# A change to a kernel

A Trainium2 kernel in raw Bass. Each change is traced through the code before it is run; then its result is given, and at the end why.

## The inputs

The reference program's inputs, by name, type and shape:

~~~text
L0_attn_x: float32 [8, 512, 256]
L0_attn_Wq: float32 [256, 256]
L0_attn_bq: float32 [256]
L0_attn_Wk: float32 [256, 256]
L0_attn_bk: float32 [256]
L0_attn_Wv: float32 [256, 256]
L0_attn_bv: float32 [256]
L0_attn_Wo: float32 [256, 256]
L0_attn_bo: float32 [256]
L0_ffn_w_gate: int32 [768, 256]
L0_ffn_w_up: int32 [768, 256]
L0_ffn_w_down: int32 [256, 768]
L1_attn_Wq: float32 [1024, 256]
L1_attn_Wk: float32 [1024, 256]
L1_attn_Wv: float32 [1024, 256]
L1_attn_Wo: float32 [256, 1024]
L1_ffn_W_r: float32 [256, 256]
L1_ffn_W_k: float32 [256, 256]
L1_ffn_W_v: float32 [256, 256]
L1_ffn_mu_r: float32 [256]
L1_ffn_mu_k: float32 [256]
~~~

## The kernel

This version passes the check below. Parts that the changes do not touch are left out, as marked.

~~~python
import numpy as np
import concourse.bass as bass
from concourse import mybir
from contextlib import ExitStack
F32 = mybir.dt.float32
F32R = mybir.dt.float32r
I32 = mybir.dt.int32
BF16 = mybir.dt.bfloat16
ALU = mybir.AluOpType
ACT = mybir.ActivationFunctionType
BATCH, T, D = 8, 512, 256
P = 128
NT = T // P
# ... lines 14 to 24 left out
NP1 = H1 // 2
# ... lines 26 to 31 left out
    def __init__(self, sem, per, before=0):
        self.sem, self.per, self.before = sem, per, before
    def at(self, i, n):
        return i * self.per + n + self.before
class Ring:
    def __init__(self, banks, full, free, before=0):
        self.banks, self.full, self.free = banks, full, free
        full.before, free.before = before, before + len(banks)
    def bank(self, n):
        return self.banks[n % len(self.banks)]
# ... lines 42 to 57 left out
def hold(nc, holder, ones):
    nc.gpsimd.tensor_tensor(holder, ones[:, 0:1], ones[:, 1:2], ALU.mult)
# ... lines 60 to 77 left out
class Weights:
# ... lines 79 to 90 left out
    def high(self, act, n):
        act.wait_ge(self.loaded[n % self.slots], 16 * (n // self.slots + 1))
        self.nc.scalar.activation(self.plan[n][1], self.raw(n), ACT.Copy).then_inc(self.high_done, 1)
# ... lines 94 to 97 left out
class Norm:
# ... lines 99 to 124 left out
    def apply(self, out, src, t):
        return self.nc.vector.tensor_scalar(out, src, self.mv[:, t, 0:1], self.rstd[:, t:t + 1],
                                            ALU.subtract, ALU.mult)
# ... lines 128 to 138 left out
def phase1(nc, block, ctx, memory, a, x_mid, tok, banks, ident, expo):
    def sb(name, shape, dt=F32):
        return memory.enter_context(nc.sbuf_tensor("l0_" + name, shape, dt))
    def sbr(name, shape, dt=F32):
        return memory.enter_context(nc.sbuf_tensor("l0_" + name, shape, dt, side="right"))
# ... lines 144 to 148 left out
    wo = [sbr("wo" + s, [P, NC, D], F32R) for s in ("_hi", "_lo")]
    wgu = [sbr("wgu" + s, [P, NC, 2 * HID], F32R) for s in ("_hi", "_lo")]
    wd = [sbr("wd" + s, [P, NM, D], F32R) for s in ("_hi", "_lo")]
    b_qkv = sb("b_qkv", [P, 3 * D])
    b_o = sbr("b_o", [P, D])
# ... lines 154 to 168 left out
    att = sbr("att", [P, NT, D])
    yT = [sbr("yT" + s, [P, NC, T], F32R) for s in ("_hi", "_lo")]
    xn = sbr("xn", [P, NT, D])
    x1 = sbr("x1", [P, NT, D])
    gated = sbr("gated", [P, 2, T])
    hid = sbr("hid", [P, 2, T])
# ... lines 175 to 178 left out
    norm_f = Norm(nc, sbr, sig, expo, "f", 3)
    with nc.sbuf_tensor("l0_staging", [P, 2 * NM, T], F32, side="right") as raw:
        pass
    hT = [sbr("hT" + s, [P, NM, T], F32R) for s in ("_hi", "_lo")]
# ... lines 183 to 204 left out
    for step in range(4):
        for j in range(4):
            scores = [("score", 2 * (step - 1) + j - 2, u) for u in range(UNITS)] if j >= 2 and step >= 1 else []
            heads += [("max", 4 * step + j)]
            heads += scores[0:3]
            heads += [("maxT", step - 1)] if j == 0 and step >= 1 else []
            heads += fill[4 * step + j]
            heads += [("pv", step - 2)] if j == 1 and step >= 2 else []
            heads += [("outT", step - 2)] if j == 3 and step >= 2 else []
            heads += scores[3:5]
    last = [[("score", p, u) for u in range(UNITS)] for p in (6, 7)]
    heads += [("maxT", 3), ("x_stats",), ("down", 0), ("pv", 2), ("x_norm",)]
    heads += last[0][0:3] + [("down", 1), ("outT", 2)] + last[0][3:5] + last[1][0:3] + [("down", 2)] + last[1][3:5]
    heads += [("down", 3), ("x2_stats",), ("pv", 3), ("outT", 3)]
# ... lines 219 to 221 left out
    order = front + heads + [("x_T", t) for t in range(NT)] + [("x2_norm",), ("loaded",)]
    ffn = {"att_T", "o", "o_stats", "o_norm", "x1_stats", "x1_norm", "x1_T", "gate", "up", "gated", "hidden", "hidden_parts", "down", "x2_stats", "x2_norm"}
    first = {"x_stats", "x_norm", "x_T"}
    loading = {"load", "loaded"}
    attention = {name for name, *_ in order} - ffn - first - loading
    def run(pieces, stages):
        for name, *k in order:
# ... lines 229 to 240 left out
    for name, *k in order:
        if name in ("x_T", "pv", "outT"):
# ... lines 243 to 256 left out
    ring_d = Ring(banks[0:3], sig("d_full", len(du)), sig("d_free", len(du)), before=NT)
# ... lines 258 to 301 left out
    def _(sp):
# ... lines 303 to 312 left out
        def next_x(i):
            sp.wait_ge(ring_d.full.sem, ring_d.arrived(i - 1, du["x_T", NT - 1]))
# ... lines 315 to 337 left out
    def _(pool):
# ... lines 339 to 355 left out
        def bias(i, t):
# ... lines 357 to 361 left out
            for e in range(2):
                s = sin[:, t, 8 * e:8 * e + 8].unsqueeze(1).broadcast_to([P, 2 * H0, 8])
                nc.gpsimd.tensor_tensor(r[:, :, e, :], x[:, :, 1 - e, :], s, ALU.mult).then_inc(rot_ready.sem, 1)
# ... lines 365 to 390 left out
    def _(act):
# ... lines 392 to 398 left out
        nc.scalar.activation(identr[:], ident[:], ACT.Copy).then_inc(identr_ready, 1)
        for b in range(len(ring_s.banks)):
            nc.scalar.activation(act_holder[:, b:b + 1], expo[:, 0:1], ACT.Copy).then_inc(ring_s.free.sem, 1)
        def x_T(i, t):
            n = du["x_T", t]
            act.wait_ge(ring_d.full.sem, ring_d.arrived(i - 1, n))
            nc.scalar.activation(xT[0][:, :, t * P:(t + 1) * P],
                                 ring_d.bank(n)[:, 0:NC * P].rearrange("p (c q) -> p c q", c=NC),
                                 ACT.Copy).then_inc(xT_hi.sem, 1)
        def qk(i, t):
            n = su["qk", t]
            act.wait_ge(ring_s.full.sem, ring_s.arrived(i, n))
            nc.scalar.activation(qkb[:, t, :], ring_s.bank(n), ACT.Copy).then_inc(ring_s.free.sem, 1)
        def v(i, b):
            n = su["v", b]
            act.wait_ge(ring_s.full.sem, ring_s.arrived(i, n))
            nc.scalar.activation(v0[:, 2 * b:2 * b + 2, :, 0:HD0].rearrange("p t h r -> p (t h) r"),
                                 ring_s.bank(n).rearrange("p (h r) -> p h r", r=HD0), ACT.Copy).then_inc(ring_s.free.sem, 1)
        def parts(i, t):
# ... lines 418 to 420 left out
            for k, (stack, step) in enumerate(((stackq, 2), (stackk, 1))):
                st = stack[:, t % 2, :].rearrange("p (h s r) -> p h s r", s=ROW0 // HD0, r=HD0)
                full = rop[:, t, k * D:(k + 1) * D].rearrange("p (h r) -> p h r", r=HD0)
                nc.scalar.activation(st[:, :, 0:step + 1:step, :],
                                     full.unsqueeze(2).broadcast_to([P, H0, 2, HD0]),
                                     ACT.Copy).then_inc(stack_hi.sem, 1)
        def stack(i, t):
            for k, dst in (("q", qT), ("k", kT)):
                for half in range(2):
                    n = su["stack", t, k, half]
                    act.wait_ge(ring_s.full.sem, ring_s.arrived(i, n))
                    nc.scalar.activation(dst[:, 4 * half:4 * half + 4, t * P:(t + 1) * P],
                                         ring_s.bank(n).rearrange("p (a b) -> p a b", b=P),
                                         ACT.Copy).then_inc(ring_s.free.sem, 1)
        def row_max(i, g):
            n = su["maxT", g]
            act.wait_ge(ring_s.full.sem, ring_s.arrived(i, n))
            nc.scalar.activation(maxT[:, g % 2, :], ring_s.bank(n)[0:4, :], ACT.Copy,
                                 scale=-1.0).then_inc(ring_s.free.sem, 1)
        def score(i, p, u):
            if u == 0 and p >= PSLOTS:
                act.wait_ge(ring_d.full.sem, ring_d.arrived(i, du["pv", (p - PSLOTS) // 2]))
# ... lines 443 to 446 left out
        def y_T(name):
            def high(i, c):
                n = eu[name, c]
                act.wait_ge(ring_e.full.sem, ring_e.arrived(i, n))
                nc.scalar.activation(yT[0][:, c, :], ring_e.bank(n), ACT.Copy).then_inc(yT_hi.sem, 1)
            return high
        def hidden_high(i, m):
            act.wait_ge(ring_e.free.sem, ring_e.free.at(i, eu["up", m] + 1))
            nc.scalar.activation(hT[0][:, m, :], hid[:, m % 2, :], ACT.Copy).then_inc(hid_hi.sem, 1)
# ... lines 456 to 462 left out
        program(act, {"load": lambda i, n: weights.high(act, n), "x_T": x_T, "qk": qk, "v": v, "parts": parts, "stack": stack, "maxT": row_max, "score": score,
                      "att_T": y_T("att_T"), "x1_T": y_T("x1_T"), "gate": gate, "hidden_parts": hidden_high})
    @block.vector
    def _(dve):
# ... lines 467 to 481 left out
        def x_T(i, t):
            n = du["x_T", t]
# ... lines 484 to 487 left out
        def bias(i, t):
# ... lines 489 to 492 left out
            nc.vector.tensor_tensor(rop[:, t, :].rearrange("p (h r) -> p h r", r=HD0),
                                    qkb[:, t, :].rearrange("p (h r) -> p h r", r=HD0),
                                    c16, ALU.mult).then_inc(rope_cos.sem, 1)
# ... lines 496 to 512 left out
        def pv(i, g):
            n = du["pv", g]
            dve.wait_ge(ring_d.full.sem, ring_d.arrived(i, n))
            nc.vector.tensor_copy(outT[:], ring_d.bank(n)).then_inc(ring_d.free.sem, 1)
        def out_T(i, g):
# ... lines 518 to 520 left out
            nc.vector.reciprocal(rden[:].unsqueeze(3), view[:, :, :, HD0:HD0 + 1]).then_inc(rden_ready.sem, 1)
            dve.wait_ge(rden_ready.sem, rden_ready.at(i, g + 1))
            dst = att[:, :, 64 * g:64 * g + 64].rearrange("p t (j r) -> p t j r", r=HD0)
            nc.vector.tensor_tensor(dst, view[:, :, :, 0:HD0], rden[:].unsqueeze(3).broadcast_to([P, NT, 4, HD0]),
                                    ALU.mult).then_inc(ring_d.free.sem, 1)
# ... lines 526 to 556 left out
        def gate(i, m):
            dve.wait_ge(th_ready.sem, th_ready.at(i, m + 1))
            nc.vector.scalar_tensor_tensor(out=gated[:, m % 2, :], in0=gated[:, m % 2, :], scalar=1.0,
                                           in1=ring_e.bank(eu["gate", m]), op0=ALU.add,
                                           op1=ALU.mult).then_inc(ring_e.free.sem, 1)
        def hidden(i, m):
# ... lines 563 to 567 left out
            nc.vector.tensor_tensor(hid[:, m % 2, :], ring_e.bank(n), gated[:, m % 2, :], ALU.mult).then_inc(ring_e.free.sem, 1)
# ... lines 569 to 577 left out
        program(dve, {
            "load": lambda i, n: weights.low(dve, n), "x_stats": x_stats, "x_norm": x_norm, "x_T": x_T, "bias": bias, "v_bias": v_bias, "rope": rope, "max": row_max, "pv": pv,
# ... lines 580 to 583 left out
    def _(pe):
# ... lines 585 to 587 left out
        def x_T(i, t):
            n = du["x_T", t]
# ... lines 590 to 594 left out
        def qk(i, t):
            n = su["qk", t]
            pe.wait_ge(ring_d.free.sem, ring_d.free.at(i - 1, du["x_T", t] + 1))
# ... lines 598 to 651 left out
        def pv(i, g):
            n = du["pv", g]
            pe.wait_ge(ring_d.free.sem, ring_d.claim(i, n))
            pe.wait_ge(masked.sem, masked.at(i, 3 * (2 * g + 2)))
            for kt in range(NT):
                for j in range(4):
                    h = 4 * g + j
                    u, c0, c1 = unit_cols(j // 2, kt)
                    last = nc.tensor.matmul(ring_d.bank(n)[32 * j:32 * j + 32, kt * P:T], v0[:, kt, h, :],
                                            probs[:, (2 * g + j % 2) % PSLOTS, u, c0:c1], start=(kt == 0),
                                            stop=(kt == NT - 1), tile_position=(0, 32 * j))
            last.then_inc(ring_d.full.sem, 1)
        def out_T(i, g):
            n = du["outT", g]
            pe.wait_ge(ring_d.free.sem, ring_d.claim(i, n))
            pe.wait_ge(ring_d.free.sem, ring_d.free.at(i, du["pv", g] + 1))
            for t in range(NT):
                last = nc.tensor.transpose(ring_d.bank(n)[:, t * P:(t + 1) * P], outT[:, t * P:(t + 1) * P], ident[:])
            last.then_inc(ring_d.full.sem, 1)
        def y_T(name, src):
            def transposes(i, c):
                n = eu[name, c]
                pe.wait_ge(ring_e.free.sem, ring_e.claim(i, n))
                if name == "att_T":
                    pe.wait_ge(ring_d.free.sem, ring_d.free.at(i, du["outT", 3] + 1))
                else:
                    pe.wait_ge(yn_ready.sem, yn_ready.at(i, NT))
                for t in range(NT):
                    last = nc.tensor.transpose(ring_e.bank(n)[:, t * P:(t + 1) * P], src[:, t, c * P:(c + 1) * P], ident[:])
                last.then_inc(ring_e.full.sem, 1)
            return transposes
        def o(i, b):
            n = eu["o", b]
            pe.wait_ge(ring_e.free.sem, ring_e.claim(i, n))
            pe.wait_ge(ring_e.free.sem, ring_e.free.at(i, eu["att_T", NC - 1] + 1))
            for t in (2 * b, 2 * b + 1):
                last = token_major(nc, ring_e.bank(n)[:, (t % 2) * D:(t % 2 + 1) * D], yT, wo, t, slice(0, D), NC)
            last.then_inc(ring_e.full.sem, 1)
        def hidden_half(name, k):
            def products(i, m):
                n = eu[name, m]
                if name == "gate" and m == 0:
                    pe.wait_ge(ring_e.free.sem, ring_e.free.at(i, eu["x1_T", NC - 1] + 1))
                else:
                    pe.wait_ge(ring_e.free.sem, ring_e.claim(i, n))
                cols = slice(k * HID + m * P, k * HID + (m + 1) * P)
                width_major(nc, ring_e.bank(n), yT, wgu, cols, NC).then_inc(ring_e.full.sem, 1)
            return products
        def down(i, t):
            n = eu["down", t // 2]
            if t == 0:
                pe.wait_ge(hid_split.sem, hid_split.at(i, NM))
            if t % 2 == 0:
                pe.wait_ge(ring_e.free.sem, ring_e.claim(i, n))
            last = token_major(nc, ring_e.bank(n)[:, (t % 2) * D:(t % 2 + 1) * D], hT, wd, t, slice(0, D), NM)
            if t % 2:
                last.then_inc(ring_e.full.sem, 1)
        program(pe, {"loaded": lambda i: pe.wait_ge(weights.low_done, len(plan)), "x_T": x_T, "qk": qk, "v": v, "stack": stack, "max": row_max, "maxT": max_T, "score": score, "pv": pv,
                     "outT": out_T, "att_T": y_T("att_T", att), "x1_T": y_T("x1_T", xn), "o": o, "gate": hidden_half("gate", 0),
                     "up": hidden_half("up", 1), "down": down})
    return [piece for piece in order if piece[0] in ffn], tail_pieces
def phase2(nc, block, ctx, memory, a, x_mid, tok, banks, ident, expo, tail):
    def sb(name, shape, dt=F32):
        return memory.enter_context(nc.sbuf_tensor("l1_" + name, shape, dt))
    def sbr(name, shape, dt=F32):
        return memory.enter_context(nc.sbuf_tensor("l1_" + name, shape, dt, side="right"))
    def sem(name):
        return ctx.enter_context(nc.semaphore("l1_" + name))
    def sig(name, per):
        return Signal(sem(name), per)
    wq = [sb("wq" + s, [P, NC, F1], F32R) for s in ("_hi", "_lo")]
    wk = [sb("wk" + s, [P, NC, F1], F32R) for s in ("_hi", "_lo")]
    wv = [sb("wv" + s, [P, NC, F1], F32R) for s in ("_hi", "_lo")]
    wo = [sb("wo" + s, [P, NP1, D], F32R) for s in ("_hi", "_lo")]
    wrkv = [sb("wrkv" + s, [P, NC, 3 * D], F32R) for s in ("_hi", "_lo")]
    mu = sb("mu", [P, 2, NC])
    xin = sb("xin", [P, NT, D])
    xT = [sb("xT" + s, [P, NC, T], F32R) for s in ("_hi", "_lo")]
    qs = sbr("qs", [P, 2, 2, T], F32R)
    ks = sbr("ks", [P, 2, 2, T], F32R)
    kl = sbr("kl", [P, 2, 2, T], F32R)
    v1 = sbr("v1", [P, NT, H1, HD1])
# ... lines 734 to 740 stand in the diff
    xs = sbr("xs", [P, NC, T + 1])
    dx = sbr("dx", [P, NC, T])
    mix = sbr("mix", [P, 2, T])
    mixk = [sbr("mixk" + s, [P, NC, T], F32R) for s in ("_hi", "_lo")]
    with ExitStack() as shared:
        mixr = [shared.enter_context(nc.sbuf_tensor("l1_mixr" + s, [P, NC, T], F32R, side="right")) for s in ("_hi", "_lo")]
    kact = [sbr("kact" + s, [P, NC, T], F32R) for s in ("_hi", "_lo")]
    sig_r = sbr("sig_r", [P, NT, D])
    relu = dx
    pool_holder = sb("pool_holder", [P, NP1])
    dve_holder = sb("dve_holder", [P, len(banks)])
    act_holder = sb("act_holder", [P, len(banks)])
    norm_x = Norm(nc, sb, sig, expo, "x", 1)
    norm_f = Norm(nc, sb, sig, expo, "f", 3)
    flat = probs[:].rearrange("p a b c -> p (a b c)")
    staging = [flat[:, s * F1:(s + 1) * F1] for s in range(2 * UNITS * BANK // F1)]
    values = [("v", t, b) for t in range(NT) for b in range(2)]
    order = [("den_last",)] + values[0:1] + [("pv_last",)] + values[1:2] + [("q", 0)] + values[2:3] + [("k", 0)] + values[3:4]
    order += [("att_last",)] + values[4:6] + [("o_last",)] + [("o_stats",)]
    early = {3: [("x3_T", 0)], 6: [("r", 1)]}
    fill = {1: values[7:8] + [("o_norm",), ("x3_stats",)], 2: [("x3_norm",)], 3: [("x3_T", 1), ("mix", 0)], 4: [("mix", 1)],
            5: [("r", 0), ("x_stats",)], 6: [("key", 0), ("x_norm",)], 7: [("key", 1)]}
    for step in range(1, NP1 + 1):
        scores = [("score", step - 1, u) for u in range(UNITS)]
        projected = [("q", step), ("k", step)] if step < NP1 else []
        order += scores[0:2] + projected[0:1] + scores[2:4]
        order += [("kact", step - 7)] if step >= 7 else []
        order += [("att", step - 3)] if step >= 3 else []
        order += [("o", step - 4)] if 4 <= step < NP1 else []
        order += early.get(step, [])
        order += projected[1:2] + (values[6:7] if step == 1 else []) + scores[4:5]
        order += fill.get(step, [])
        order += [("den", step - 2)] if step >= 2 else []
        order += [("out", 0)] if step == NP1 else []
        order += [("pv", step - 2)] if step >= 2 else []
    order += [("o", NP1 - 4), ("o", NP1 - 3), ("out", 1), ("att", NP1 - 2)] + [("x_T", t) for t in range(NT)]
    order += [("o", NP1 - 2), ("x4_stats",), ("x4_norm",)]
    mixing = {"pv_last", "den_last", "att_last", "o_last", "o_stats", "o_norm", "x3_stats", "x3_norm", "x3_T", "mix", "r", "key", "kact", "out", "x4_stats", "x4_norm"}
    first = {"x_stats", "x_norm", "x_T"}
    attention = {name for name, *_ in order} - mixing - first
    def run(pieces, stages):
        for name, *k in order:
            for names, i in stages:
                if name in names and name in pieces:
                    pieces[name](i, *k)
    tail_order, tail_pieces = tail
    high = lambda *numbers: [("high", n) for n in numbers]
    low = lambda *numbers: [("low", n) for n in numbers]
    between = {("att_T", NC - 1): [("credit",)] + high(0, 1, 2, 3, 4), ("x1_T", 0): low(0), ("x1_T", NC - 1): low(1) + high(5, 6),
               ("hidden_parts", 0): low(2), ("hidden_parts", 1): low(3) + high(7), ("hidden_parts", 2): low(4) + high(8),
               ("hidden_parts", 3): low(5) + high(9), ("hidden_parts", 4): [("x_stats",)] + high(10),
               ("hidden_parts", 5): [("constants",), ("x_norm",)], ("down", 0): low(6, 7) + [("x_T", t) for t in range(NT)],
               ("down", 1): low(8, 9, 10) + high(11, 12, 13) + low(11, 12, 13) + high(14, 15) + low(14, 15)}
    def program(eng, pieces):
        for name, *k in tail_order:
            if name in tail_pieces[eng.engine]:
                tail_pieces[eng.engine][name](BATCH - 1, *k)
            for added, *k in between.get((name, *k), []):
                if added in pieces:
                    pieces[added](0, *k)
        if "ready" in pieces:
            pieces["ready"]()
        run(pieces, [(first, 1), (attention, 0)])
        with eng.Fori(1, BATCH - 1) as i:
            run(pieces, [(first, i + 1), (attention, i), (mixing, i - 1)])
        run(pieces, [(attention, BATCH - 1), (mixing, BATCH - 2)])
        run(pieces, [(mixing, BATCH - 1)])
    du = uses([u for u in order if u[0] in ("x_T", "q", "k", "pv", "den")] + [("den", NP1 - 1), ("pv", NP1 - 1)])
    s_uses = [u for u in order if u[0] in ("v", "score", "x3_T", "r", "key", "out")]
    s_uses += [("none",)] * (-len(s_uses) % 3)
    su = uses(s_uses)
    ou = uses([("o", 0), ("o", 1)])
    ring_d = Ring(banks[0:3], sig("d_full", len(du)), sig("d_free", len(du)), before=NT + 2)
    def skipped(i, name, k):
        if not isinstance(i, int):
            return 0
        return {(0, "x_T", NT - 1): 2, (BATCH - 1, "pv", NP1 - 2): NT}.get((i, name, k), 0)
    ring_s = Ring(banks[3:6], sig("s_full", len(s_uses)), sig("s_free", len(s_uses)))
    def counted(j, *use):
        count = 1
        following = [(j, name) for name, *_ in s_uses[su[use] + 1:]]
        if isinstance(j, int):
            following += [(j + 1, name) for name, *_ in s_uses]
        for it, name in following:
            if name == "none" or isinstance(it, int) and name in {0: mixing, BATCH: attention}.get(it, ()):
                count += 1
            else:
                break
        return count
    ring_o = Ring(banks[6:8], sig("o_full", len(ou)), sig("o_free", len(ou)))
    x_loaded = sig("x_loaded", 16)
    res_loaded = sig("res_loaded", 16)
    x_stored = sig("x_stored", 16)
    xn_ready = sig("xn_ready", NT)
    xT_hi = sig("xT_hi", NT)
    yn_ready = sig("yn_ready", NT)
    x3_ready = sig("x3_ready", 1)
    x4_ready = sig("x4_ready", 1)
    proj_hi = sig("proj_hi", 4 * NP1)
    k_twice = sig("k_twice", 2 * NP1)
    exped = sig("exped", 2 * NP1)
    masked = sig("masked", 3 * NP1)
    summed = sig("summed", 3 * NP1)
    attT_hi = sig("attT_hi", NP1)
    att_split = sig("att_split", NP1)
    att_used = sig("att_used", NP1 - 2)
    normed = sig("normed", NT // 2 + NT)
    dx_ready = sig("dx_ready", NC)
    mix_ready = sig("mix_ready", 2 * NC)
    mix_hi = sig("mix_hi", 2 * NC)
    mix_split = sig("mix_split", 2 * NC)
    gated = sig("gated", 2)
    sq_ready = sig("sq_ready", NC)
    kact_hi = sig("kact_hi", NC)
    kact_split = sig("kact_split", NC)
    c_loaded = sem("c_loaded")
    consts = sem("consts")
    plan = []
    for name, dst in (("wv1", wv), ("wq1", wq), ("wk1", wk), ("wrkv", wrkv)):
        for c in range(NC):
            plan.append((a[name][c * P:(c + 1) * P, :], dst[0][:, c, :], dst[1][:, c, :], False))
    for c in range(NP1):
        plan.append((a["wo1"][c * P:(c + 1) * P, :], wo[0][:, c, :], wo[1][:, c, :], False))
    weights = Weights(nc, sem, plan, staging)
    @block.sync
    def _(sp):
        tail_pieces[sp.engine]["attended"]()
        sp.dma_start(xin[:], tok(x_mid, 0)).then_inc(x_loaded.sem, 16)
        for n in range(len(plan)):
            weights.load(sp, n)
        tail_pieces[sp.engine]["store"]()
        tail_pieces[sp.engine]["stored"]()
        def next_x(i):
            sp.wait_ge(ring_d.full.sem, ring_d.arrived(i - 1, du["x_T", NT - 1]))
            sp.dma_start(xin[:], tok(x_mid, i + 1)).then_inc(x_loaded.sem, 16)
        def store(i):
            sp.wait_ge(x4_ready.sem, x4_ready.at(i, 1))
            sp.dma_start(tok(a["out"], i), x3[:]).then_inc(x_stored.sem, 16)
        def residual(i, first=False):
            if not first:
                sp.wait_ge(x_stored.sem, x_stored.at(i, 0))
            sp.dma_start(x3[:], tok(x_mid, i)).then_inc(res_loaded.sem, 16)
        next_x(0)
        residual(0, first=True)
        with sp.Fori(1, BATCH - 1) as i:
            next_x(i)
            store(i - 1)
            residual(i)
        store(BATCH - 2)
        residual(BATCH - 1)
        store(BATCH - 1)
        sp.wait_ge(x_stored.sem, x_stored.at(BATCH, 0))
    @block.gpsimd
    def _(pool):
        def score(i, p, u):
            if u == UNITS - 1:
                pool.wait_ge(exped.sem, exped.at(i, 2 * p + 2))
                hold(nc, pool_holder[:, p:p + 1], expo)
                mask_pair(pool, nc, probs[:, p % 2, :, :], masked)
                tile0, tile1 = probs[:, p % 2, 0:3:2, P:T], probs[:, p % 2, 1:4:2, 0:T - P]
                tile2 = probs[:, p % 2, 4, :].rearrange("p (e q) -> p e q", e=2)
                tile3 = probs[:, p % 2, 1:4:2, T - P:T]
                total = keysum[:, p % 2, :, :]
                if p >= 2:
                    pool.wait_ge(ring_d.full.sem, ring_d.arrived(i, du["den", p - 2]))
                pool.wait_ge(masked.sem, masked.at(i, 3 * p + 3))
                nc.gpsimd.tensor_tensor(total, tile0, tile1, ALU.add).then_inc(summed.sem, 1)
                pool.wait_ge(summed.sem, summed.at(i, 3 * p + 1))
                nc.gpsimd.tensor_tensor(total[:, :, P:3 * P], total[:, :, P:3 * P], tile2, ALU.add).then_inc(summed.sem, 1)
                pool.wait_ge(summed.sem, summed.at(i, 3 * p + 2))
# ... lines 911 to 917 stand in the diff
                pool.wait_ge(mix_hi.sem, mix_hi.at(i, 2 * c + k + 1))
                nc.gpsimd.tensor_tensor(dst[1][:, c, :], mix[:, k, :], dst[0][:, c, :].bitcast(F32),
                                        ALU.subtract).then_inc(mix_split.sem, 1)
        def key(i, c):
            pool.wait_ge(kact_hi.sem, kact_hi.at(i, c + 1))
            nc.gpsimd.tensor_tensor(kact[1][:, c, :], relu[:, c, :], kact[0][:, c, :].bitcast(F32),
                                    ALU.subtract).then_inc(kact_split.sem, 1)
        def constants(i):
            tail_pieces[pool.engine]["hidden_done"]()
            nc.gpsimd.memset(ones[:], 1.0).then_inc(consts, 1)
            nc.gpsimd.memset(kl[:].bitcast(F32), 0.0).then_inc(consts, 1)
            nc.gpsimd.memset(xs[:, :, 0:1], 0.0).then_inc(consts, 1)
        program(pool, {
            "constants": constants, "x_stats": lambda i: norm_x.gpsimd(pool, i, 0), "score": score, "att": att_low,
            "att_last": lambda i: att_low(i, NP1 - 1),
            "o_stats": lambda i: norm_f.gpsimd(pool, i, 0), "x3_stats": lambda i: norm_f.gpsimd(pool, i, 1),
            "mix": mixed, "kact": key, "x4_stats": lambda i: norm_f.gpsimd(pool, i, 2)})
    @block.scalar
    def _(act):
        def credit(i):
            act.dma_start(mu[:], a["mu"]).then_inc(c_loaded, 16)
            for b in range(len(ring_s.banks)):
                nc.scalar.activation(act_holder[:, b:b + 1], expo[:, 0:1], ACT.Copy).then_inc(ring_s.free.sem, 1)
        def x_T(i, t):
            n = du["x_T", t]
            act.wait_ge(ring_d.full.sem, ring_d.arrived(i - 1, n))
            nc.scalar.activation(xT[0][:, :, t * P:(t + 1) * P],
                                 ring_d.bank(n)[:, 0:NC * P].rearrange("p (c q) -> p c q", c=NC),
                                 ACT.Copy).then_inc(xT_hi.sem, 1)
        def v(i, t, b):
            n = su["v", t, b]
            act.wait_ge(ring_s.full.sem, ring_s.arrived(i, n))
            nc.scalar.activation(v1[:, t, 8 * b:8 * b + 8, 0:HD1], ring_s.bank(n).rearrange("p (h r) -> p h r", r=HD1),
                                 ACT.Copy).then_inc(ring_s.free.sem, counted(i, "v", t, b))
        def projected(name, dst):
            def high(i, p):
                n = du[name, p]
                act.wait_ge(ring_d.full.sem, ring_d.arrived(i, n))
                for e in range(2):
                    half = slice(64 * e, 64 * e + 64)
                    nc.scalar.activation(dst[half, p % 2, e, :], ring_d.bank(n)[half, :], ACT.Copy).then_inc(proj_hi.sem, 1)
            return high
        def score(i, p, u):
            if u == 0 and p >= 2:
                act.wait_ge(ring_d.full.sem, ring_d.arrived(i, du["pv", p - 2]))
            n = su["score", p, u]
            act.wait_ge(ring_s.full.sem, ring_s.arrived(i, n))
            nc.scalar.activation(probs[:, p % 2, u, :], ring_s.bank(n), ACT.Tanh,
                                 scale=HD1 ** -0.5 / CLAMP).then_inc(ring_s.free.sem, counted(i, "score", p, u))
            if u >= UNITS - 2:
                part = probs[:, p % 2, 0:3, :] if u == UNITS - 2 else probs[:, p % 2, 3:5, :]
                act.wait_ge(ring_s.free.sem, ring_s.free.at(i, su["score", p, 2 if u == UNITS - 2 else u] + 1))
                nc.scalar.activation(part, part, ACT.Exp, scale=CLAMP).then_inc(exped.sem, 1)
        def att_high(i, p):
# ... lines 972 to 978 stand in the diff
                nc.scalar.activation(dst[0][:, c, :], mix[:, k, :], ACT.Copy).then_inc(mix_hi.sem, 1)
        def receptance(i, b):
            n = su["r", b]
            act.wait_ge(ring_s.full.sem, ring_s.arrived(i + 1, n))
            nc.scalar.activation(sig_r[:, 2 * b:2 * b + 2, :].rearrange("p t d -> p (t d)"), ring_s.bank(n), ACT.Tanh,
                                 scale=0.5).then_inc(ring_s.free.sem, counted(i + 1, "r", b))
        def x3_T(i, c):
            n = su["x3_T", c]
            act.wait_ge(ring_s.full.sem, ring_s.arrived(i + 1, n))
            nc.scalar.activation(xs[:, c, 1:T + 1], ring_s.bank(n), ACT.Copy).then_inc(ring_s.free.sem, counted(i + 1, "x3_T", c))
        def out(i, b):
            n = su["out", b]
            act.wait_ge(ring_s.full.sem, ring_s.arrived(i + 1, n))
            nc.scalar.activation(mix[:, b, :], ring_s.bank(n), ACT.Copy).then_inc(ring_s.free.sem, counted(i + 1, "out", b))
        def relu_key(i, c):
            n = su["key", c]
            act.wait_ge(ring_s.full.sem, ring_s.arrived(i + 1, n))
            nc.scalar.activation(relu[:, c, :], ring_s.bank(n), ACT.Relu).then_inc(ring_s.free.sem, counted(i + 1, "key", c))
        def key(i, c):
            act.wait_ge(sq_ready.sem, sq_ready.at(i, c + 1))
            nc.scalar.activation(kact[0][:, c, :], relu[:, c, :], ACT.Copy).then_inc(kact_hi.sem, 1)
        program(act, {"credit": credit, "high": lambda i, n: weights.high(act, n), "x_T": x_T, "v": v, "q": projected("q", qs), "k": projected("k", ks), "score": score, "att": att_high,
                      "att_last": lambda i: att_high(i, NP1 - 1),
                      "x3_T": x3_T, "mix": mixed, "r": receptance, "key": relu_key, "kact": key, "out": out})
    @block.vector
    def _(dve):
        def credit(i):
            for b, ring in enumerate((ring_d, ring_d, ring_d, ring_o, ring_o)):
                nc.vector.memset(dve_holder[:, b:b + 1], 0.0).then_inc(ring.free.sem, 1)
        def ready():
            dve.wait_ge(c_loaded, 16)
            dve.wait_ge(consts, 3)
        def x_stats(i):
            dve.wait_ge(x_loaded.sem, x_loaded.at(i, 16))
            norm_x.statistics(dve, i, 0, lambda t: xin[:, t, :], EPS)
        def x_norm(i):
            dve.wait_ge(norm_x.rstd_ready.sem, norm_x.rstd_ready.at(i, 1))
            for t in range(NT):
                norm_x.apply(xin[:, t, :], xin[:, t, :], t).then_inc(xn_ready.sem, 1)
        def x_T(i, t):
            n = du["x_T", t]
            dve.wait_ge(xT_hi.sem, xT_hi.at(i, t + 1))
            cols = slice(t * P, (t + 1) * P)
            nc.vector.tensor_tensor(xT[1][:, :, cols], ring_d.bank(n)[:, 0:NC * P].rearrange("p (c q) -> p c q", c=NC),
                                    xT[0][:, :, cols].bitcast(F32), ALU.subtract).then_inc(ring_d.free.sem, 1 + skipped(i, "x_T", t))
        def q(i, p):
            n, slot = du["q", p], p % 2
            dve.wait_ge(proj_hi.sem, proj_hi.at(i, 4 * p + 2))
            for e in range(2):
                half, other = slice(64 * e, 64 * e + 64), slice(64 - 64 * e, 128 - 64 * e)
                low = nc.vector.tensor_tensor(qs[other, slot, e, :], ring_d.bank(n)[half, :], qs[half, slot, e, :].bitcast(F32),
                                              ALU.subtract)
            low.then_inc(ring_d.free.sem, 1)
        def k(i, p):
            n, slot = du["k", p], p % 2
            halves = [(slice(64 * e, 64 * e + 64), slice(64 - 64 * e, 128 - 64 * e)) for e in range(2)]
            dve.wait_ge(proj_hi.sem, proj_hi.at(i, 4 * p + 4))
            for e, (half, other) in enumerate(halves):
                low = nc.vector.tensor_tensor(kl[half, slot, e, :], ring_d.bank(n)[half, :], ks[half, slot, e, :].bitcast(F32),
                                              ALU.subtract)
            low.then_inc(ring_d.free.sem, 1)
            for e, (half, other) in enumerate(halves):
# ... lines 1041 to 1055 stand in the diff
            norm_f.statistics(dve, i, 0, o_half, EPS)
        def o_norm(i):
            dve.wait_ge(norm_f.rstd_ready.sem, norm_f.rstd_ready.at(i, 1))
            for t in range(NT):
                norm_f.apply(xn[:, t, :], o_half(t), t).then_inc((normed, ring_o.free)[t % 2].sem, 1)
            dve.wait_ge(res_loaded.sem, res_loaded.at(i, 16))
            dve.wait_ge(normed.sem, normed.at(i, NT // 2))
            dve.wait_ge(ring_o.free.sem, ring_o.free.at(i, 2))
            nc.vector.tensor_tensor(x3[:], x3[:], xn[:], ALU.add).then_inc(x3_ready.sem, 1)
        def x3_stats(i):
            dve.wait_ge(x3_ready.sem, x3_ready.at(i, 1))
            norm_f.statistics(dve, i, 1, lambda t: x3[:, t, :], EPS)
        def x3_norm(i):
            dve.wait_ge(norm_f.rstd_ready.sem, norm_f.rstd_ready.at(i, 2))
            for t in range(NT):
                norm_f.apply(xn[:, t, :], x3[:, t, :], t).then_inc(yn_ready.sem, 1)
        def mixed(i, c):
            dve.wait_ge(ring_s.free.sem, ring_s.free.at(i + 1, su["x3_T", c] + 1))
            nc.vector.tensor_tensor(dx[:, c, :], xs[:, c, 1:T + 1], xs[:, c, 0:T], ALU.subtract).then_inc(dx_ready.sem, 1)
            dve.wait_ge(dx_ready.sem, dx_ready.at(i, c + 1))
            if c >= 1:
                dve.wait_ge(mix_split.sem, mix_split.at(i, 2 * c))
            for k in range(2):
                nc.vector.scalar_tensor_tensor(out=mix[:, k, :], in0=dx[:, c, :], scalar=mu[:, k, c:c + 1],
                                               in1=xs[:, c, 0:T], op0=ALU.mult, op1=ALU.add).then_inc(mix_ready.sem, 1)
        def key(i, c):
            dve.wait_ge(ring_s.free.sem, ring_s.free.at(i + 1, su["key", c] + 1))
            nc.vector.tensor_tensor(relu[:, c, :], relu[:, c, :], relu[:, c, :], ALU.mult).then_inc(sq_ready.sem, 1)
        def out(i, b):
            dve.wait_ge(ring_s.free.sem, ring_s.free.at(i + 1, su["out", b] + 1))
            nc.vector.scalar_tensor_tensor(out=xn[:, 2 * b:2 * b + 2, :].rearrange("p t d -> p (t d)"),
                                           in0=sig_r[:, 2 * b:2 * b + 2, :].rearrange("p t d -> p (t d)"), scalar=1.0,
                                           in1=mix[:, b, :], op0=ALU.add, op1=ALU.mult).then_inc(gated.sem, 1)
        def x4_stats(i):
            dve.wait_ge(gated.sem, gated.at(i, 2))
            norm_f.statistics(dve, i, 2, lambda t: xn[:, t, :], 4 * EPS)
        def x4_norm(i):
            dve.wait_ge(norm_f.rstd_ready.sem, norm_f.rstd_ready.at(i, 3))
            for t in range(NT):
                norm_f.apply(xn[:, t, :], xn[:, t, :], t).then_inc(normed.sem, 1)
            dve.wait_ge(normed.sem, normed.at(i, NT // 2 + NT))
            nc.vector.tensor_tensor(x3[:], x3[:], xn[:], ALU.add).then_inc(x4_ready.sem, 1)
        program(dve, {"credit": credit, "ready": ready, "low": lambda i, n: weights.low(dve, n), "x_stats": x_stats, "x_norm": x_norm, "x_T": x_T, "q": q, "k": k, "den": den, "den_last": lambda i: den(i, NP1 - 1),
                      "pv": pv, "pv_last": lambda i: pv(i, NP1 - 1), "o_stats": o_stats, "o_norm": o_norm, "x3_stats": x3_stats, "x3_norm": x3_norm,
                      "mix": mixed, "key": key, "out": out, "x4_stats": x4_stats, "x4_norm": x4_norm})
    @block.tensor
    def _(pe):
        def ready():
            pe.wait_ge(consts, 3)
            pe.wait_ge(weights.low_done, len(plan))
        def x_T(i, t):
            n = du["x_T", t]
            pe.wait_ge(ring_d.free.sem, ring_d.claim(i - 1, n))
            pe.wait_ge(xn_ready.sem, xn_ready.at(i, t + 1))
            for c in range(NC):
                last = nc.tensor.transpose(ring_d.bank(n)[:, c * P:(c + 1) * P], xin[:, t, c * P:(c + 1) * P], ident[:])
            last.then_inc(ring_d.full.sem, 1 + skipped(i, "x_T", t))
        def v(i, t, b):
            n = su["v", t, b]
            if n == 0:
                pe.wait_ge(ring_d.free.sem, ring_d.free.at(i - 1, du["x_T", NT - 1] + 1))
            pe.wait_ge(ring_s.free.sem, ring_s.claim(i, n))
            token_major(nc, ring_s.bank(n), xT, wv, t, slice(b * BANK, (b + 1) * BANK), NC).then_inc(ring_s.full.sem, counted(i, "v", t, b))
        def projected(name, w):
            def products(i, p):
                n = du[name, p]
                pe.wait_ge(ring_d.free.sem, ring_d.claim(i, n))
                width_major(nc, ring_d.bank(n), xT, w, slice(p * P, (p + 1) * P), NC).then_inc(ring_d.full.sem, 1)
            return products
        def score(i, p, u):
            slot, n = p % 2, su["score", p, u]
            if u == 0:
                pe.wait_ge(k_twice.sem, k_twice.at(i, 2 * p + 2))
            pe.wait_ge(ring_s.free.sem, ring_s.claim(i, n))
            for e in range(2):
                for kt in range(NT):
                    unit, c0, c1 = unit_cols(e, kt)
                    if unit == u:
                        bank = ring_s.bank(n)[:, c0:c1]
                        nc.tensor.matmul(bank, ks[:, slot, e, kt * P:(kt + 1) * P], qs[:, slot, e, kt * P:T],
# ... lines 1136 to 1139 left out
        def pv(i, p):
            n = du["pv", p]
# ... lines 1142 to 1149 left out
            last.then_inc(ring_d.full.sem, 1 + skipped(i, "pv", p))
# ... lines 1151 to 1160 left out
        def o(i, p):
            if p == 0:
                pe.wait_ge(ring_o.free.sem, ring_o.claim(i, 1))
            pe.wait_ge(att_split.sem, att_split.at(i, p + 1))
            for t in range(NT):
                terms = split_terms(*attT, *wo)
                for k, (l, r) in enumerate(terms):
                    ends = p == NP1 - 1 and t % 2 == 1 and k == len(terms) - 1
# ... lines 1169 to 1173 left out
            if p < NP1 - 2:
# ... lines 1175 to 1195 left out
        program(pe, {"ready": ready, "x_T": x_T, "v": v, "q": projected("q", wq), "k": projected("k", wk), "score": score, "pv": pv,
                     "den": den, "pv_last": lambda i: pv(i, NP1 - 1), "den_last": lambda i: den(i, NP1 - 1),
                     "o": o, "o_last": lambda i: o(i, NP1 - 1), "x3_T": x3_T, "key": key,
# ... lines 1199 to 1224 left out
~~~

## The check

Each version is built for the chip and then run in the instruction-level simulator with its race detector on. The run must end, and the outputs must be finite and agree with the reference within bounds. A version can fail by a data race, a semaphore race, a deadlock, NaN or inf, wrong values, a read of memory that it has not written, or a refusal by the build. The simulator fills memory that was never written with NaN and refuses most reads of bytes that still belong to an earlier tile. The race detector takes semaphore waits and drains, with what follows from them, as order. Queue order serves between TensorE's matmuls and transposes, except in the row-tile case below; on another engine it does not order a compute instruction's write after an earlier compute instruction's read, whatever the distance. It also counts as data races, when nothing orders them, two engines on one PSUM bank and 32-partition quadrant, reads included; two matmuls from different row tiles of one tiling mode into one bank and quadrant; and two Pool instructions in which different Q7 cores both read or both write the same 16 partitions, the cores being counted from each operand's start partition. A wait on an engine's compute instruction covers its earlier compute instructions. Most reads of SBUF or PSUM bytes last written under another tensor's name are refused, padding included.

## Change 1, to the kernel above

~~~diff
--- before.py
+++ after.py
@@ -734,7 +734,7 @@
     ones = sb("ones", [P, HD1])
     probs = sb("probs", [P, 2, UNITS, BANK])
     keysum = sbr("keysum", [P, 2, 2, T - P])
-    att = sbr("att", [P, T])
+    att = sbr("att", [P, 2, T])
     attT = [sbr("attT" + s, [P, 2, T], F32R) for s in ("_hi", "_lo")]
     xn = sbr("xn", [P, NT, D])
     x3 = sbr("x3", [P, NT, D])
@@ -911,7 +911,7 @@
                 nc.gpsimd.tensor_tensor(total[:, :, 2 * P:3 * P], total[:, :, 2 * P:3 * P], tile3, ALU.add).then_inc(summed.sem, 1)
         def att_low(i, p):
             pool.wait_ge(attT_hi.sem, attT_hi.at(i, p + 1))
-            nc.gpsimd.tensor_tensor(attT[1][:, p % 2, :], att[:], attT[0][:, p % 2, :].bitcast(F32),
+            nc.gpsimd.tensor_tensor(attT[1][:, p % 2, :], att[:, p % 2, :], attT[0][:, p % 2, :].bitcast(F32),
                                     ALU.subtract).then_inc(att_split.sem, 1)
         def mixed(i, c):
             for k, dst in enumerate((mixr, mixk)):
@@ -972,7 +972,7 @@
             act.wait_ge(ring_d.free.sem, ring_d.free.at(i, du["pv", p] + 1))
             if p >= 2:
                 act.wait_ge(att_used.sem, att_used.at(i, p - 1))
-            nc.scalar.activation(attT[0][:, p % 2, :], att[:], ACT.Copy).then_inc(attT_hi.sem, 1)
+            nc.scalar.activation(attT[0][:, p % 2, :], att[:, p % 2, :], ACT.Copy).then_inc(attT_hi.sem, 1)
         def mixed(i, c):
             for k, dst in enumerate((mixr, mixk)):
                 act.wait_ge(mix_ready.sem, mix_ready.at(i, 2 * c + k + 1))
@@ -1041,15 +1041,15 @@
                 nc.vector.tensor_copy(ks[other, slot, e, :], ks[half, slot, e, :].bitcast(F32)).then_inc(k_twice.sem, 1)
         def den(i, p):
             n = du["den", p]
-            if p >= 1:
-                dve.wait_ge(att_split.sem, att_split.at(i, p))
+            if p >= 2:
+                dve.wait_ge(att_split.sem, att_split.at(i, p - 1))
             dve.wait_ge(ring_d.full.sem, ring_d.arrived(i, n))
-            nc.vector.reciprocal(att[:], ring_d.bank(n)).then_inc(ring_d.free.sem, 1)
+            nc.vector.reciprocal(att[:, p % 2, :], ring_d.bank(n)).then_inc(ring_d.free.sem, 1)
         def pv(i, p):
             n = du["pv", p]
             dve.wait_ge(ring_d.free.sem, ring_d.free.at(i, n))
             dve.wait_ge(ring_d.full.sem, ring_d.arrived(i, n))
-            nc.vector.tensor_tensor(att[:], att[:], ring_d.bank(n), ALU.mult).then_inc(ring_d.free.sem, 1 + skipped(i, "pv", p))
+            nc.vector.tensor_tensor(att[:, p % 2, :], att[:, p % 2, :], ring_d.bank(n), ALU.mult).then_inc(ring_d.free.sem, 1 + skipped(i, "pv", p))
         o_half = lambda t: ring_o.bank(t // 2)[:, (t % 2) * D:(t % 2 + 1) * D]
         def o_stats(i):
             dve.wait_ge(ring_o.full.sem, ring_o.arrived(i, 1))
~~~

### Trace

1. The hunks, in order:
   - `att` goes from `[P, T]` to `[P, 2, T]`, right side: 2048 to 4096 bytes per partition.
   - `att_low` (Pool) reads `att[:, p % 2, :]`.
   - `att_high` (ScalarE) reads the same slot.
   - `den` (VectorE) waits for `att_split.at(i, p - 1)` from p = 2, instead of `at(i, p)` from p = 1, and writes slot `p % 2`.
   - `pv` (VectorE) multiplies in that slot.

2. Sizes. `values` has two 512-column banks per token tile, so F1 = 1024. Each bank holds eight heads, so HD1 = 64, H1 = 16 and NP1 = 8. Every new operand is a 512-element fp32 row over 128 partitions, legal for its engine. Pool still touches only SBUF.

3. Does `den(p)` overwrite a slot still being read? At p = 2 it waits for one split in this trip, `att_low(0)`, which itself waited for `att_high(0)`. At p = 4 it waits for three, covering p = 2. At p = 7 (`den_last`) it waits for six, covering p = 5, the last user of slot 1. Each wait covers the Pool read and, through `attT_hi`, the ScalarE read.

4. `den(i, 0)` and `den(i, 1)` have no such wait, while slots 0 and 1 were last read for p = 6 and 7 of trip i-1. On VectorE, `o_stats(i-1)` precedes both and waits for `ring_o.full`. The `o_last` matmuls behind it come after `att_split.at(i, p + 1)` with p = 7, that is, all eight splits. In trip 0 no earlier reader exists. The slots are safe.

5. Does `pv(p)` see the reciprocal? `dve.wait_ge(ring_d.free.sem, ring_d.free.at(i, n))` needs the n earlier uses freed, and `den(p)` is the last of them. That also finishes everything VectorE issued before `den(p)`, so the looser wait does not remove VectorE's ordering against itself. Between `den(6)` and `pv(6)` stands `out(0)`, with its own wait on `ring_s.free`.

6. `attT` keeps its guards. From p = 2, `att_high(p)` waits for `att_used.at(i, p - 1)`. At p = 0 and 1 it follows `pv`, hence `o_stats`. `att_split` and `attT_hi` each have one incrementing engine. The new wait is weaker, so no cycle appears.

7. Space in bytes, left side:
   - `wq`, `wk`, `wv`: 49152
   - `wo`: 16384
   - `wrkv`: 12288
   - `mu`, `xin`, `xT`: 16 + 4096 + 8192
   - `ones`, `probs`: 256 + 20480

   That makes 110864. Right side:
   - `qs`, `ks`, `kl`: 24576
   - `v1`: 16384
   - `keysum`: 6144
   - `att`: 4096
   - `attT`: 8192
   - `xn`, `x3`: 8192
   - `xs`: 4104
   - `dx`, `mix`: 8192
   - `mixk`: 8192
   - `kact`, over `mixr`: 8192
   - `sig_r`: 4096

   That makes 100360. The sum is 211224. The Trainium skill's SBUF page gives about 208 KiB usable. This leaves about 1600 for holders, two norms, `ident` and `expo`, whose exact sizes are not all printed. Holders are 32 + 32 + 32 bytes. The fit is narrow but plausible.

8. Growth on the right side also moves every later right-side tensor 2048 bytes deeper. Does that matter? The layer-0 tail runs inside phase 2's program, and `constants` calls `hidden_done` before it clears `kl` and `xs`. This indicates that the two layers share right-side bytes, so live layer-0 tensors must be checked against the moved ones.

9. Layer-0 depths from the right end. `hidden_parts` runs 0 to 5, which points to NM = 6 and HID = 768. Then `wo` ends at 4096, `wgu` at 28672, `wd` at 40960, `b_o` at 41984, `att` at 46080, `yT` at 54272, `xn` at 58368, `x1` at 62464, `gated` at 66560 and `hid` at 70656; next come `norm_f` and `hT`. Lines 154 to 168 and 175 to 178 are left out. The depths assume that the first block adds nothing on the right side, and that the second adds little after `hid`.

10. Layer-1 depths. `keysum` ends at 47104. Before the change `att` ended at 49152, `attT` at 57344, `xn` at 61440, `x3` at 65536 and `xs` at 69640. After it they end at 51200, 59392, 63488, 67584 and 71688.

11. `xs[:, :, 0:1]` starts at its two row starts. Formerly these lay at depths 69640 and 67588, both inside dead `hid`. Now they lie at 71688 and 69636. The first is 1032 bytes past `hid`, beyond a small norm, inside `hT_hi`. Pool clears it in `constants`, placed after `("hidden_parts", 5)`, when only the hidden stage is done. TensorE's `down` still reads `hT`. `down` waits for `hid_split`, and no printed line orders Pool's memset against it.

12. A second overlap: `attT_lo` now spans 55296 to 59392 and enters `x1` (58368 to 62464) by 1024 bytes, where formerly it stopped at 57344. If `x1` carries the tail's result, its store DMA may still be reading it. `att_low(0, 0)` runs in step 3. The first wait that follows `stored` is `x_stats(1)`, on `x_loaded`, in step 5. Nothing printed orders the DMA read before Pool's write. The tail's store line is not printed, so this stays secondary.

13. The slot logic of steps 3 to 6 holds, so the double buffer itself is sound. The fault likely to be met first is the moved `xs` clear against `hT` during the tail, an unordered write and read. A refused read under another tensor's name is the other face of the same overlap. Both rest on addresses inferred around unprinted allocations, so a pass remains possible. The forecast is a data race.

Verdict before the run: it fails with a data race (chance of passing: 42 in 100).

### Result

The version failed with a data race.

~~~text
RaceCondition: Single-core race (core 0)
READ(l0_hT_hi) without proper synchronization with prior op WRITE(l1_xs) which is Pool instruction #491, but this READ is only synchronized with Pool instructions through #488.
Prior Instruction I-5019 :  PL Memset out=[dt.float32@l1_xs_set:[[1026, 128], [513, 2]]] mode=Const constant=0  update:S[l1_consts]++1
Current Instruction I-7746 :  PE Matmult out=[dt.float32@psum_set+3584:[[4096, 128], [1, 256]]] in=[dt.float32r@l0_wd_hi_set+1280:[[1536, 128], [1, 256]], dt.float32r@l0_hT_hi_set+2816:[[3072, 128], [1, 128]]] start_tensor_calc=False stop_tensor_calc=False tile_size=(128, 128) tile_position=(0, 0) 
~~~

## Trying a fix

Step 11 found this: Pool's `l1_consts` memset of `l1_xs` meets TensorE's `down` read of `l0_hT_hi`, synchronized only through Pool #488, not #491. Declaring the doubled `att` before `xs` is at fault. A repair must restore those depths; step 12's `attT_lo` shift goes too.

~~~diff
--- before.py
+++ after.py
@@ -735,5 +735,5 @@
     probs = sb("probs", [P, 2, UNITS, BANK])
     keysum = sbr("keysum", [P, 2, 2, T - P])
-    att = sbr("att", [P, 2, T])
+    att = [sbr("att", [P, T])]
     attT = [sbr("attT" + s, [P, 2, T], F32R) for s in ("_hi", "_lo")]
     xn = sbr("xn", [P, NT, D])
@@ -747,4 +747,5 @@
     kact = [sbr("kact" + s, [P, NC, T], F32R) for s in ("_hi", "_lo")]
     sig_r = sbr("sig_r", [P, NT, D])
+    att.append(sbr("att_odd", [P, T]))
     relu = dx
     pool_holder = sb("pool_holder", [P, NP1])
@@ -912,5 +913,5 @@
         def att_low(i, p):
             pool.wait_ge(attT_hi.sem, attT_hi.at(i, p + 1))
-            nc.gpsimd.tensor_tensor(attT[1][:, p % 2, :], att[:, p % 2, :], attT[0][:, p % 2, :].bitcast(F32),
+            nc.gpsimd.tensor_tensor(attT[1][:, p % 2, :], att[p % 2][:], attT[0][:, p % 2, :].bitcast(F32),
                                     ALU.subtract).then_inc(att_split.sem, 1)
         def mixed(i, c):
@@ -973,5 +974,5 @@
             if p >= 2:
                 act.wait_ge(att_used.sem, att_used.at(i, p - 1))
-            nc.scalar.activation(attT[0][:, p % 2, :], att[:, p % 2, :], ACT.Copy).then_inc(attT_hi.sem, 1)
+            nc.scalar.activation(attT[0][:, p % 2, :], att[p % 2][:], ACT.Copy).then_inc(attT_hi.sem, 1)
         def mixed(i, c):
             for k, dst in enumerate((mixr, mixk)):
@@ -1045,10 +1046,10 @@
                 dve.wait_ge(att_split.sem, att_split.at(i, p - 1))
             dve.wait_ge(ring_d.full.sem, ring_d.arrived(i, n))
-            nc.vector.reciprocal(att[:, p % 2, :], ring_d.bank(n)).then_inc(ring_d.free.sem, 1)
+            nc.vector.reciprocal(att[p % 2][:], ring_d.bank(n)).then_inc(ring_d.free.sem, 1)
         def pv(i, p):
             n = du["pv", p]
             dve.wait_ge(ring_d.free.sem, ring_d.free.at(i, n))
             dve.wait_ge(ring_d.full.sem, ring_d.arrived(i, n))
-            nc.vector.tensor_tensor(att[:, p % 2, :], att[:, p % 2, :], ring_d.bank(n), ALU.mult).then_inc(ring_d.free.sem, 1 + skipped(i, "pv", p))
+            nc.vector.tensor_tensor(att[p % 2][:], att[p % 2][:], ring_d.bank(n), ALU.mult).then_inc(ring_d.free.sem, 1 + skipped(i, "pv", p))
         o_half = lambda t: ring_o.bank(t // 2)[:, (t % 2) * D:(t % 2 + 1) * D]
         def o_stats(i):
~~~

Every earlier right-side tensor returns to its passing depth, because the odd slot is allocated after `sig_r`, the last one. The space total equals that of the failing version, which was built. The two slots and the looser split wait stay. The new risk is what layer 0 kept under `att_odd`; its first write, `den(0, 1)`, waits for TensorE well after the tail's `down`. A fault in the double buffer hidden until now remains possible but unlikely. Chance of passing: 88 in 100.

The patched version passed the check.

The run confirms that the check passes with both slots kept; the patched version was not run on a chip. It cures the fault: `xs` and `attT` regain their passing depths, no order is added, and nothing of the change is given up. The cause's "A repair must restore those depths" is too strong, since ordering the memset after the last `down` read would remove the reported race too, though not the overlap of step 12. What layer 0 keeps under `att_odd` rests on left-out lines.

## Why change 1 failed

The rule comes from the message: two accesses to the same bytes by different engines, at least one of them a write, need a synchronising chain. The memset's only printed guard against the tail is `hidden_done`, and TensorE takes `consts` only in `ready`, after the tail, so nothing holds the memset behind the `down` reads.

In the passing kernel the address protected these lines: both row starts of `xs` fell inside `hid`, dead once the hidden stage was done.

A chip would be harmed too: the bytes are physically shared, and a zero landing before the read replaces a hidden value. The Trainium skill's architecture overview calls unsynchronised access to one memory a real hazard.

The trace in hindsight. Step 11 decided it. Steps 9 and 11 rested on left-out allocations and a guessed small norm. The result supports them: rows of 1536 for `wd` and 3072 for `hT` give NM = 6, and a word at depth 71688 falls within the reported 128 columns if the gap after `hid` is 8 bytes or more and under 520. Step 7's space doubt is settled, since the version was built and ran into the race. Step 12's second fault, `attT_lo` in `x1`, is not settled; the patched version returns `attT_lo` to end at 57344, short of `x1`, which starts at 58368, so it does not have that overlap. The pass agrees with steps 3 to 6 on the slots.

To carry over. When a buffer grows in a side of SBUF that two overlapping phases share, recompute the depth of every later tensor, and check each early write to the moved ones, such as a setup memset, against the earlier phase's tensors still being read or written there.
